# A change to a kernel

A Trainium2 kernel in Tile. Each change is traced through the code before it is run; then its result is given, and at the end why.

## The inputs

From the reference program:

~~~python
kernel_name = 'mk_gnn_preln_d1_gnn_r8_3a1a56'
_drawn_inputs = setup_inputs
def setup_inputs(seed: int=0):
    np.random.seed(seed)
    _w = jnp.asarray
    def _rec_inputs():
        import jax
        import jax.numpy as jnp
        _gk = jax.random.key(seed)
        x = -0.0009044 + 1 * jax.random.normal(jax.random.fold_in(_gk, 1), (12500, 32), jnp.float32)
        src = jax.random.randint(jax.random.fold_in(_gk, 2), (400000,), 0, 12500, jnp.int32)
        dst = jax.random.randint(jax.random.fold_in(_gk, 3), (400000,), 0, 12500, jnp.int32)
        _o = jnp.argsort(dst, stable=True)
        src = src[_o]
        dst = dst[_o]
        edge_attr_32 = 0.000196303 + 1.00016 * jax.random.normal(jax.random.fold_in(_gk, 11), (400000, 32), jnp.float32)
        return (x, src, dst, edge_attr_32)
    x, src, dst, edge_attr_32 = _rec_inputs()
    def _L0_gnn_setup():
        import jax, jax.numpy as jnp
        import numpy as np
        N_NODES = 6250
        N_EDGES = 100000
        X_DIM = 32
        E_DIM = 32
        HID = 64
        OUT = 32
        key = jax.random.key(seed)
        ks = jax.random.split(key, 6)
        x = jax.random.normal(ks[0], (N_NODES, X_DIM), dtype=jnp.float32)
        edge_index = jax.random.randint(ks[1], (2, N_EDGES), 0, N_NODES, dtype=jnp.int64)
        edge_attr = jax.random.normal(ks[2], (N_EDGES, E_DIM), dtype=jnp.float32)
        in_dim = 2 * X_DIM + E_DIM
        W1 = jax.random.normal(ks[3], (in_dim, HID), dtype=jnp.float32) * (1.0 / np.sqrt(in_dim))
        b1 = jnp.zeros((HID,), dtype=jnp.float32)
        W2 = jax.random.normal(ks[4], (HID, OUT), dtype=jnp.float32) * (1.0 / np.sqrt(HID))
        b2 = jnp.zeros((OUT,), dtype=jnp.float32)
        return {'x': x, 'edge_index': edge_index, 'edge_attr': edge_attr, 'W1': W1, 'b1': b1, 'W2': W2, 'b2': b2}
    _L0_gnn_all = _L0_gnn_setup()
    _L0_gnn_in = {k: v for k, v in _L0_gnn_all.items() if k in ('W1', 'b1', 'W2', 'b2')}
    del _L0_gnn_all
    return {'x': x, 'src': src, 'dst': dst, 'edge_attr_32': edge_attr_32, 'L0_gnn_W1': _L0_gnn_in['W1'], 'L0_gnn_b1': _L0_gnn_in['b1'], 'L0_gnn_W2': _L0_gnn_in['W2'], 'L0_gnn_b2': _L0_gnn_in['b2']}
def setup_inputs(seed=0):
    import zlib
    import numpy as np
    out = dict(_drawn_inputs(seed))
    spreads = {'L0_gnn_b1': (0.0, 0.1), 'L0_gnn_b2': (0.0, 0.1)}
    factors = {}
    for name, (base, spread) in spreads.items():
        noise = np.random.default_rng([zlib.crc32(name.encode()), seed]).standard_normal(out[name].shape)
        drawn = base * np.exp(spread * noise) if base else spread * noise
        out[name] = jnp.asarray(drawn.astype(out[name].dtype))
    for name, factor in factors.items():
        out[name] = (out[name] * factor).astype(out[name].dtype)
    return out
~~~

## The kernel

This version passes the check below. Parts that the changes do not touch are left out, as marked.

~~~python
from contextlib import ExitStack
import concourse.bass as bass
import concourse.tile as tile
from concourse import mybir
from concourse.masks import make_identity
from concourse._compat import with_exitstack
F32 = mybir.dt.float32
F32R = mybir.dt.float32r
F16 = mybir.dt.float16
BF16 = mybir.dt.bfloat16
I32 = mybir.dt.int32
AF = mybir.ActivationFunctionType
# ... lines 13 to 15 left out
PSUM = bass.MemoryType.PSUM
# ... lines 17 to 21 left out
P = 128
N = 12500
E = 400000
D = 32
HID = 64
NT = 98
NP = P * NT
NS = 4
W = 32
ROWS = 24
SHIFT = 8
C = 512
J = C // P
K = C // D
HALF = K // 2
NCH = 196
# ... lines 38 to 42 left out
LOAD = 4
A1 = 7
A0 = NT // A1
MM = 4
MMC = range(2, NCH - 2)
# ... lines 48 to 50 left out
SOME = 3
AHEAD = 4
BLOCK = 14
NB = NCH // BLOCK
FIRST = 16
LATE = NCH - 8
PIECE = 2 * A0
GP = 3
HELD = {0: (3, 'b1'), 2: (3, 'b2'), 4: (3, 'b3'), 6: (3, 'n0'), 8: (2, 'ht'), 10: (2, 'tr'), 12: (2, 'ea'), 14: (2, 'of'), 16: (2, 'lv'), 18: (2, 'a2'), 20: (2, 'a3'), 22: (2, 'b0')}
SOON = {(3, 0): 'a0', (3, 6): 'a2', (4, 0): 'a3', (4, 6): 'b0', (5, 0): 'b1', (5, 6): 'b2'}
ROUND = 12582912.0
LOW = 1e30
BY_ACT = range(A1 - 3, A1)
ZERO = 392
WEIGHTS = 6 * HID + D + P + 1
EPS = 1e-5
def ap(t, offset, dims):
    return bass.AP(tensor=t.tensor, offset=t.offset + offset, ap=dims)
@with_exitstack
def gnn_kernel(ctx, tc, x, src, src_mm, src_t, dst, dst_ext, lo, lo_c, ends_b, edge_attr, weights, w1, w2, b2, out):
    nc = tc.nc
    const = ctx.enter_context(tc.tile_pool(name="const", bufs=1))
    dram = ctx.enter_context(tc.tile_pool(name="dram", bufs=1, space=DRAM))
    gathered = ctx.enter_context(tc.tile_pool(name="gathered", bufs=14))
    h_d = dram.tile([NP, D], F32, name="h_d")
    q_d = dram.tile([NP, HID], F32, name="q_d")
    pen_d = dram.tile([EP], BF16, name="pen_d")
    top_d = dram.tile([NP, D], F32, name="top_d")
# ... lines 79 to 81 left out
    src_i = const.tile([P, NCH, K], I32, name="src_i")
    nc.sync.dma_start(src_i[:, :MMC.start].rearrange("p c t -> p (c t)"), src[:, :MMC.start * K])
    xs = const.tile([P, NT, D], F32, name="xs")
    x_rows = x
# ... lines 86 to 116 left out
    w1a = wt[:, 4 * HID:5 * HID]
    w1c = wt[:, 5 * HID:6 * HID]
    w2x = wt[:, 6 * HID:6 * HID + D]
    b2r = wt[:, 6 * HID + D:6 * HID + D + P]
    b1c = wt[:, 6 * HID + D + P:WEIGHTS]
# ... lines 122 to 124 left out
    lane = const.tile([P, 1], F32, name="lane")
    nc.gpsimd.iota(lane, pattern=[[0, 1]], base=0, channel_multiplier=1, allow_small_or_imprecise_dtypes=True)
    sound = const.tile([P, 1], F32, name="sound")
# ... lines 128 to 131 left out
    general_i = const.tile([1, 1], I32, name="general_i")
    late_lo = const.tile([P, NCH - 1 - LATE], F32, name="late_lo")
    def gather(c):
        n = min(K - MM * (c in MMC), (SE - c * C) // D) - (c in MMX)
        parts = []
        for k in range(0, n, SOME):
            parts.append(gathered.tile([P, SOME, D], F32, name="gh"))
            for i in range(min(SOME, n - k)):
                ins = nc.gpsimd.indirect_dma_start(
                    out=parts[-1][:, i, :], out_offset=None, in_=h_d[:, :],
                    in_offset=bass.IndirectOffsetOnAxis(ap=src_i[:, c, k + i:k + i + 1], axis=0))
                hold(c, k + i, ins)
        return parts
    early = ctx.enter_context(tc.tile_pool(name="early", bufs=2))
    raws = []
    def raw_gather(i):
        raws.append(early.tile([P, HALF, D], F32, name="xg", bufs=3))
        for k in range(HALF):
            nc.gpsimd.indirect_dma_start(
                out=raws[i][:, k, :], out_offset=None, in_=x[:, :],
                in_offset=bass.IndirectOffsetOnAxis(ap=src_i[:, i // 2, i % 2 * HALF + k:i % 2 * HALF + k + 1],
                                                    axis=0))
    for i in range(3):
        raw_gather(i)
    early_ps = ctx.enter_context(tc.tile_pool(name="early_ps", bufs=1, space=PSUM))
# ... lines 157 to 168 left out
    def hold(c, i, ins):
        at = HELD.get(i + c % 2 * (K - MM))
        if at and c // 2 - at[0] >= 0:
            waiting.append((ins, (c // 2 - at[0], at[1])))
        if (c, i) in SOON:
            waiting.append((ins, (0, SOON[c, i])))
    waiting = []
    hts = {}
    loaded_b, ats = {}, {}
    def group(out, of, last=None):
        nc.vector.tensor_scalar(out, of, 1.0 / A0, 0.5 / A0 - 0.5, op0=ALU.mult, op1=ALU.add)
        nc.vector.tensor_scalar(out, out, ROUND, None, op0=ALU.add)
        nc.vector.tensor_scalar(out if last is None else last, out, ROUND, None, op0=ALU.subtract)
# ... lines 182 to 192 left out
    def load_key_x(c):
        if c in MMX:
            two = early.tile([P, ZERO], F32R, name="zero", bufs=1)
# ... lines 196 to 199 left out
    def one_hot_x(c):
        if c in MMX:
            key, mask, spaces = extras[c]
            for k in range(0, A1, 2):
                if k:
                    spaces.append(early.tile([P, HALF, D], F32R, name="xg", bufs=3).rearrange("p k d -> p (k d)"))
# ... lines 206 to 221 left out
            hots[c] = early.tile([P, A1, MM * P], F32R, name="hot", bufs=2)
# ... lines 223 to 243 left out
    def tile(c, m):
        if c not in MMC or m == MM and c not in MMX:
            return
        if m == 0:
            mm_rows[c] = early.tile([P, MM, D], F32, name="gm", bufs=6)
        if m < MM:
            hot = [hots[c][:, k, m * P:(m + 1) * P] for k in range(A1)]
            mask, row = masks[c][:, m], mm_rows[c][:, m]
        else:
            _, mask, spaces = extras.pop(c)
            hot = [spaces[k // 2][:, k % 2 * P:(k % 2 + 1) * P] for k in range(A1)]
            row = gh[c][-1][:, SOME - 1]
        po = early_ps.tile([P, C], F32, name="pv", bufs=3)[:, :D * A0]
        for k in range(A1):
            for part in range(2):
                ins = nc.tensor.matmul(po, hot[k], hs[:, part, k].rearrange("p f a -> p (f a)"),
                                 start=(k == 0 and part == 0), stop=(k == A1 - 1 and part == 1))
        if m == 0 and c % 2 == 0:
            passes(c // 2 - 2, "n0", ins)
        passes(c // 2 - 1, "ab"[c % 2] + str(m), ins)
        of_group = po.rearrange("p (f a) -> p f a", a=A0)
        one = early.tile([P, D, A0], F32, name="one", bufs=2)
        nc.vector.tensor_tensor(one, of_group, mask[:, None, :].to_broadcast([P, D, A0]), op=ALU.mult)
        nc.vector.tensor_reduce(row, one, axis=AX.X, op=ALU.max)
    turned = set()
    def to_features(c, part):
        if c >= NCH or (c, part) in turned:
            return
        turned.add((c, part))
        if c not in hts:
            hts[c] = early.tile([P, K, D], F32, name="ht", bufs=4)
        ht = hts[c]
        n = min(K - MM * (c in MMC), (SE - c * C) // D)
        if part < J:
            r = slice(part * SOME, min((part + 1) * SOME, n))
            if r.start < n:
                nc.vector.transpose(ht[:, r].rearrange("p k e -> p (k e)"),
                                    gh[c][part][:, :r.stop - r.start].rearrange("p k f -> p (k f)"))
        elif c in MMC:
            nc.vector.transpose(ht[:, n:].rearrange("p k e -> p (k e)"),
                                mm_rows.pop(c).rearrange("p k f -> p (k f)"))
        else:
            for k in range(J, len(gh[c])):
                r = slice(k * SOME, min((k + 1) * SOME, n))
                nc.vector.transpose(ht[:, r].rearrange("p k e -> p (k e)"),
                                    gh[c][k][:, :r.stop - r.start].rearrange("p k f -> p (k f)"))
            if n < K:
                nc.vector.memset(ht[:, n:], 0.0)
# ... lines 292 to 297 left out
    def make_block(b):
        di, dn, lo_b, hi_b = loaded_b.pop(b)
        at = ats[b] = early.tile([P, NS * BLOCK, J], F32, name="at")
# ... lines 301 to 306 left out
        nc.vector.scalar_tensor_tensor(at, at, 1.0, step, op0=ALU.add, op1=ALU.mult)
        nc.vector.tensor_tensor(wide, hi_b, lo_b, op=ALU.subtract)
        nc.vector.tensor_reduce(bad[:, b, 1:2], wide, axis=AX.X, op=ALU.max)
    with tc.tile_pool(name="nodes", bufs=1) as pool, tc.tile_pool(name="nodes_ps", bufs=2, space=PSUM) as ps:
# ... lines 311 to 319 left out
        shares = [(pool.tile([P, 2, PIECE], F32, name=f"st{k}"), r) for k, r in enumerate(pieces)]
        def total(out, of):
            nc.vector.tensor_reduce(out, of, axis=AX.X, op=ALU.add)
        def norm_1(st, sq, h, of):
            n = of.shape[1]
            total(st[:, 0, :n], of)
            nc.vector.scalar_tensor_tensor(h, st[:, 0, :n, None].to_broadcast([P, n, D]), -1.0 / D, of,
                                           op0=ALU.mult, op1=ALU.add)
            nc.scalar.activation(sq, h, AF.Square)
        def norm_2(st, sq):
            n = sq.shape[1]
            total(st[:, 1, :n], sq)
            nc.scalar.activation(st[:, 0, :n], st[:, 1, :n], AF.Sqrt, scale=1.0 / D, bias=eps)
        def norm_3(st, h):
            n = h.shape[1]
            nc.vector.reciprocal(st[:, 1, :n], st[:, 0, :n])
            nc.vector.scalar_tensor_tensor(h, h, 0.0, st[:, 1, :n, None].to_broadcast([P, n, D]),
                                           op0=ALU.max, op1=ALU.mult)
        raw_st, raw_sq = {}, {}
        def raw_1(i):
            raw_st[i] = early.tile([P, 2, HALF], F32, name="xt", bufs=2)
            if i // 2 not in hts:
                hts[i // 2] = early.tile([P, K, D], F32, name="ht", bufs=4)
            raw_sq[i] = hts[i // 2][:, i % 2 * HALF:(i % 2 + 1) * HALF]
# ... lines 344 to 350 left out
        for k in (0, 1, GP, 2):
            st, r = shares[k]
            norm_1(st, sq[:, r], h[:, r], xs[:, r])
        for st, r in shares:
            norm_2(st, sq[:, r])
        for st, r in shares:
# ... lines 357 to 360 left out
        steps = [[(k, min(4, NT - k)) for k in range(t, min(t + 16, NT), 4)] for t in range(0, NT, 16)]
        hts_q = []
        def q_transpose(i):
            fours = steps[i]
            rows = fours[0][1] * D
            hp = ps.tile([P, 4, P], F32, name="hp")
            for j, (k, n) in enumerate(fours):
                nc.tensor.transpose(hp[:n * D, j], h[:, k:k + n].rearrange("p t f -> p (t f)"), ident)
            hts_q.append(pool.tile([P, 4, P], F32, name="hq", bufs=2))
            nc.vector.tensor_copy(hts_q[i][:rows, :len(fours)], hp[:rows, :len(fours)])
        def q_multiply(i):
            fours = steps[i]
            qs = pool.tile([P, 16, HID], F32, name="qs", bufs=4)
            for j in range(0, len(fours), 2):
                two = fours[j:j + 2]
                pp = ps.tile([P, 8, HID], F32, name="pp", bufs=2)
                for m, (k, n) in enumerate(two):
                    nc.tensor.matmul(pp[:, 4 * m:4 * m + n].rearrange("p t o -> p (t o)"), hts_q[i][:n * D, j + m],
                                     wq[:n * D, :n * HID], start=True, stop=True)
                k, n = two[0][0] - fours[0][0], sum(n for _, n in two)
                nc.scalar.activation(qs[:, k:k + n], pp[:, :n], AF.Copy)
            k, n = fours[0][0], sum(n for _, n in fours)
            nc.sync.dma_start(q_v[:, k:k + n], qs[:, :n])
        def parts_of(k):
            r = pieces[k]
            g = slice(r.start // A0, r.stop // A0)
            return [h[:, r].rearrange("p (g a) f -> p g a f", a=A0)] + \
                [hs[:, part, g].rearrange("p g f a -> p g a f") for part in range(2)]
        def split_1(k):
            hr, h1, _ = parts_of(k)
            nc.scalar.activation(h1, hr, AF.Copy)
        def split_2(k):
            hr, h1, h2 = parts_of(k)
            nc.vector.tensor_tensor(h2, hr, h1, op=ALU.subtract)
# ... lines 395 to 399 left out
        group(key, sp, key16)
        nc.sync.dma_start(key_d.rearrange("(p e) -> p e", p=P), key16)
        load_keys(MMC.start, nc.sync)
        de = pool.tile([P, EP // P + 1], I32, name="de")
# ... lines 404 to 423 left out
        nc.vector.tensor_tensor(late_lo, start[:, 0:1].to_broadcast([P, NCH - 1 - LATE]), lo_w[:, LATE:NCH - 1],
                                op=ALU.subtract)
        nc.vector.tensor_tensor(below, start[:, None, :].to_broadcast([P, NCH // 2, 2]), lo_w.rearrange("p (c x) -> p c x", x=2)[:, :, 0:1]
                                .to_broadcast([P, NCH // 2, 2]), op=ALU.subtract)
        pen = pool.tile([P, EP // P], BF16, name="pen")
        for k in range(0, EP // P, EP // P // 4):
            r = slice(k, k + EP // P // 4)
            nc.vector.tensor_tensor(pen[:, r], de[:, k + 1:k + 1 + EP // P // 4], de[:, r], op=ALU.not_equal)
            nc.scalar.activation(pen[:, r], pen[:, r], AF.Copy, scale=-LOW)
        nc.sync.dma_start(pen_d.rearrange("(p e) -> p e", p=P), pen)
    ea_v = edge_attr.rearrange("s f e -> (s f) e")
    with tc.tile_pool(name="edges", bufs=3) as pool, tc.tile_pool(name="edges_ps", bufs=1, space=PSUM) as ps:
        loaded = {}
        wide = {}
        windows = {}
        ofs = {}
        bases = {}
        banks = {}
        fetched, spans = {}, {}
        late_x = {}
        late = {}
        edges = {}
        q_two = ap(q_d, 0, [[HID, NP - SHIFT], [SHIFT * HID, 2], [1, HID]])
        def load_edges(c):
            if c < NCH:
                n = min(LOAD, NCH - c) * C
                edges[c] = pool.tile([P, LOAD * C], F32, name="ea", bufs=2)
                nc.sync.dma_start(edges[c][:, :n], ea_v[:, c * C:c * C + n])
        def load_wide(t, of, c, n, queue):
            if c:
                queue.dma_start(t[:, :n], ap(of[0], of[1] + c * C, [[S, NS], [0, D], [1, n]]))
            else:
                for s in range(NS):
                    queue.dma_start(t[s * D:(s + 1) * D, :n], ap(of[0], of[1] + s * S, [[0, D], [1, n]]))
        def load(c, queue=nc.scalar):
            if c % LOAD == 0:
                n = min(LOAD, NCH - c) * C
                if c not in edges:
                    load_edges(c)
                ea = edges.pop(c)
                db = pool.tile([P, LOAD * C], I32, name="db", bufs=2)
                pb = pool.tile([P, LOAD * C], BF16, name="pb", bufs=2)
                if c:
                    load_wide(db, (dst_ext, 1), c, n, queue)
                    load_wide(pb, (pen_d, 0), c, n, queue)
                wide[c] = db, pb
                for k in range(c, min(c + LOAD, NCH)):
                    loaded[k] = [t[:, (k - c) * C:(k - c + 1) * C] for t in (ea, db, pb)]
            if c % 2 == 0:
                _, base = nc.values_load_multi_w_load_instructions(
                    lo_i[0:1, c:c + 2], engines=[SP], min_val=0, max_val=N,
                    skip_runtime_bounds_check_because="dst is a node, or N where the host pads")
                for k in range(2):
                    bases[c + k] = base[k * NS:(k + 1) * NS]
# ... lines 478 to 490 stand in the diff
                nc.scalar.activation(spans[c // 2], fetched.pop(c // 2), AF.Copy)
# ... lines 492 to 499 stand in the diff
            return last
        def blocks(c):
            return min(J, -(-(SE - c * C) // P))
        def leave_1(c, sm):
            px = early_ps.tile([P, C], F32, name="pv", bufs=3).rearrange("p (j q) -> p j q", j=J)
            n = blocks(c)
            for j in range(n):
                passes(c // 2 + 1, "tr", nc.tensor.transpose(px[:, j, :], sm[:, j * P:(j + 1) * P], ident))
            so = pool.tile([P, J, P], F32, name="so", bufs=2)
            nc.vector.tensor_tensor(so[:, :n], px[:, :n], b2r[:, None, :].to_broadcast([P, n, P]), op=ALU.add)
            return so
        def leave_2(c, sos, last):
            n = 1 + (c < NCH - 2)
            pw = early_ps.tile([P, C], F32, name="pv", bufs=3)[:, :n * 2 * D]
            for x in range(2):
                to = x % n * 2 * D
                for j in range(blocks(c + x)):
                    for g in range(2):
                        ins = nc.tensor.matmul(pw[g * 2 * W:(g + 1) * 2 * W, to:to + 2 * D],
                                         last[x][:, j, 2 * g:2 * g + 2].rearrange("p s w -> p (s w)"),
                                         sos[x][:, j, g * 2 * D:(g + 1) * 2 * D], start=(j == 0 and x < n),
# ... lines 521 to 532 stand in the diff
            for x in range(2):
# ... lines 534 to 541 stand in the diff
        def rows_of(i, r, spaces):
# ... lines 543 to 562 stand in the diff
            nc.gpsimd.indirect_dma_start(
                out=ew, out_offset=None, in_=out[:, :],
                in_offset=bass.IndirectOffsetOnAxis(ap=at[:, NCH - 2 - LATE:], axis=0))
# ... lines 566 to 581 stand in the diff
            return ins
        def edges_into(c):
            if c < NCH:
                two = [ps.tile([P, 2, C], F32, name=f"ph{k}") for k in range(NS // 2)]
                ph = [two[s // 2][:, s % 2] for s in range(NS)]
                banks[c] = two
                passes(c // 2 - 1, "ea", into_ph(ph, [(w1c, loaded[c + x][0]) for x in range(2)], True, False))
                return ph
        def windows_into(c, ph):
# ... lines 591 to 596 stand in the diff
        for c in range(2, AHEAD):
            load(c)
        load_wide(wide[0][1], (pen_d, 0), 0, LOAD * C, nc.sync)
        one_hots_act(3)
        tile(2, 0)
        raw_1(3)
        one_hots(3, 0, 2)
        tile(2, 1)
        raw_2(3)
        one_hots(3, 2, BY_ACT.start)
        mask_of(3)
        raw_3(3)
        tile(2, 2)
        make_block(0)
        tile(2, 3)
        for c in range(2):
            window_hots(c)
        nc.scalar.dma_start(ap(top_d, 0, [[NT * D, P], [ZERO, NT * D // ZERO], [1, ZERO]]),
                            zero[:, None, :].to_broadcast([P, NT * D // ZERO, ZERO]))
        tile(3, 0)
        ph = edges_into(0)
        for k in range(2, 4):
            gh[k] = gather(k)
        for k in range(J):
            to_features(2, k)
        to_features(2, J)
        tile(3, 1)
        to_features(3, 0)
        tile(3, 2)
        windows_into(0, ph)
        for k in range(2, 4):
# ... lines 628 to 634 stand in the diff
            for k in range(c + AHEAD, min(c + AHEAD + 2, NCH)):
                load(k)
            b_next = (c + 3 * AHEAD) // BLOCK
            if c % LOAD and b_next < NB and b_next not in ats and b_next not in loaded_b:
# ... lines 639 to 695 stand in the diff
                tile(a, 2)
            if c:
                to_features(a, 2)
                tile(a, 3)
            one_hots_act(a + 2)
            load_keys(a + KEYS)
            load_key_x(b + 2)
            if c:
# ... lines 704 to 719 stand in the diff
            one_hots(a + 2, 2, BY_ACT.start)
            mask_of(a + 2)
            one_hot_x(b)
# ... lines 723 to 736 stand in the diff
            if (c + 4) % BLOCK == 0 and (c + 4) // BLOCK < NB:
                make_block((c + 4) // BLOCK)
# ... lines 739 to 753 stand in the diff
            if c == (NB - 1) * BLOCK + 2:
                bp = early_ps.tile([P, C], F32, name="pv", bufs=3)[:, 0:1]
                nc.tensor.matmul(bp, ones_p, worst, start=True, stop=True)
                nc.vector.tensor_copy(general_i, bp[0:1])
                nc.vector.tensor_scalar(sound, bp, 1.0, 1.0, op0=ALU.min, op1=ALU.subtract)
                late_i, late_o = late_rows()
            if c == (NB - 1) * BLOCK:
                nc.vector.tensor_scalar(bad[:, :NB, 1], bad[:, :NB, 1], float(ROWS), None, op0=ALU.is_ge)
                own = lo_i.rearrange("p (c x) s -> p c x s", x=2)
                half = NCH // 4
                for k in range(2):
                    r = slice(k * half, (k + 1) * half)
                    gap = early.tile([P, NS * BLOCK, J], F32, name="step", bufs=1).rearrange("p a b -> p (a b)")
                    gap = gap[0:1, :half * NS].rearrange("p (c s) -> p c s", s=NS)
                    nc.vector.tensor_tensor(gap, own[:, r, 1], own[:, r, 0], op=ALU.subtract)
                    nc.vector.tensor_scalar(gap, gap, float(SHIFT), None, op0=ALU.is_lt)
                    nc.vector.tensor_reduce(bad[0:1, NB + 3, k:k + 1], gap, axis=AX.XY, op=ALU.max)
                    n = half - k
                    nc.vector.tensor_tensor(gap[:, :n], own[:, r.start + 1:r.start + 1 + n, 0], own[:, r.start:r.start + n, 0],
                                            op=ALU.subtract)
                    nc.vector.tensor_scalar(gap[:, :n], gap[:, :n], float(SHIFT + W - 1), None, op0=ALU.is_gt)
                    nc.vector.tensor_reduce(bad[0:1, NB + 4, k:k + 1], gap[:, :n], axis=AX.XY, op=ALU.max)
                near = bad[0:1, NB:NB + 3].rearrange("p a b -> p (a b)")
                for k, of in enumerate(((NCH - 3, 0), (NCH - 2, LATE))):
                    nc.vector.tensor_tensor(near[:, k * (NS - 1):(k + 1) * (NS - 1)], lo_i[:, of[0], :NS - 1],
                                            lo_i[:, of[1], 1:], op=ALU.subtract)
                nc.vector.tensor_scalar(near, near, float(-W), None, op0=ALU.is_gt)
                worst = pool.tile([P, 1], F32, name="worst", bufs=1)
                nc.vector.tensor_reduce(worst, bad, axis=AX.XY, op=ALU.max)
        for ins, at in waiting:
            if at not in passed:
# ... lines 785 to 796 stand in the diff
        with tc.If(flag > 0):
            with tc.tile_pool(name="general", bufs=1) as gp, tc.tile_pool(name="general_ps", bufs=1, space=PSUM) as ps:
                acc_v = acc_d.rearrange("(p t) f -> p (t f)", p=P)
                nc.vector.memset(acc, 0.0)
                nc.sync.dma_start(acc_v, acc.rearrange("p t f -> p (t f)"))
                lower = gp.tile([P, P], F32, name="lower")
                nc.gpsimd.iota(lower, pattern=[[-1, P]], base=0, channel_multiplier=1,
                               allow_small_or_imprecise_dtypes=True)
                nc.vector.tensor_scalar(lower, lower, 0.0, None, op0=ALU.is_gt)
                w1f = gp.tile([3 * D, HID], F32, name="w1f")
                nc.sync.dma_start(w1f, w1)
                w2f = gp.tile([HID + 1, D], F32, name="w2f")
                nc.sync.dma_start(w2f[:HID], w2)
                nc.sync.dma_start(w2f[HID:], b2[None, :])
                hid = gp.tile([HID + 1, P], F32, name="hid1")
                nc.vector.memset(hid[HID:], 1.0)
                dst_t = dst_ext[1:1 + EP].rearrange("(s t p) -> s t p", s=NS, p=P)
                ea_t = edge_attr.rearrange("s f (t p) -> s t f p", p=P)
                with tc.For_i(0, TS, 1) as i:
                    for s in range(NS):
                        d_ap = dst_t[s, bass.ds(i, 1), :]
                        dc = gp.tile([P, 1], I32, name="dc")
                        dr = gp.tile([P, P], I32, name="dr")
                        sc = gp.tile([P, 1], I32, name="sc")
                        nc.sync.dma_start(dc, d_ap.rearrange("o p -> p o"))
                        nc.sync.dma_start(dr, d_ap.to_broadcast([P, P]))
                        nc.sync.dma_start(sc, src_t[s, bass.ds(i, 1), :].rearrange("o p -> p o"))
                        xg = gp.tile([P, 2 * D], F32, name="xg")
                        for k, idx in ((0, sc), (1, dc)):
                            nc.gpsimd.indirect_dma_start(
                                out=xg[:, k * D:(k + 1) * D], out_offset=None, in_=h_d[:, :],
                                in_offset=bass.IndirectOffsetOnAxis(ap=idx[:, :1], axis=0))
                        xt = gp.tile([3 * D, P], F32, name="xt")
                        nc.sync.dma_start(xt[2 * D:], ea_t[s, bass.ds(i, 1)].rearrange("o f p -> (o f) p"))
                        pg = ps.tile([2 * D, P], F32, name="pg")
                        nc.tensor.transpose(pg, xg, ident)
                        nc.vector.tensor_copy(xt[:2 * D], pg)
                        p1 = ps.tile([HID, P], F32, name="p1")
                        nc.tensor.matmul(p1, w1f, xt, start=True, stop=True)
                        nc.scalar.activation(hid[:HID], p1, AF.Relu, bias=b1c[:HID])
                        p2 = ps.tile([P, D], F32, name="p2")
                        nc.tensor.matmul(p2, hid, w2f, start=True, stop=True)
# ... lines 839 to 847 left out
                        nc.vector.tensor_tensor(sb, sb, eq[:, :, None].to_broadcast([P, P, D]), op=ALU.mult)
                        top = gp.tile([P, D], F32, name="top")
                        nc.vector.tensor_reduce(top, sb.rearrange("p j f -> p f j"), axis=AX.X, op=ALU.max)
                        nc.vector.tensor_tensor(eq, eq, lower, op=ALU.mult)
                        rep = gp.tile([P, 1], F32, name="rep")
                        nc.vector.tensor_reduce(rep, eq, axis=AX.X, op=ALU.max)
                        nc.vector.scalar_tensor_tensor(rep, rep, float(NP), dcf, op0=ALU.mult, op1=ALU.add)
                        to = gp.tile([P, 1], I32, name="to")
                        nc.vector.tensor_copy(to, rep)
                        old = gp.tile([P, D], F32, name="old")
                        nc.gpsimd.indirect_dma_start(
                            out=old, out_offset=None, in_=acc_d[:, :],
                            in_offset=bass.IndirectOffsetOnAxis(ap=dc[:, :1], axis=0))
                        nc.vector.tensor_tensor(top, top, old, op=ALU.max)
                        nc.gpsimd.indirect_dma_start(
                            out=acc_d[:, :], out_offset=bass.IndirectOffsetOnAxis(ap=to[:, :1], axis=0),
                            in_=top, in_offset=None, bounds_check=NP - 1, oob_is_err=False)
                nc.sync.dma_start(acc.rearrange("p t f -> p (t f)"), acc_v)
                nc.scalar.dma_start(part, h_v)
                nc.vector.tensor_tensor(acc, acc, part, op=ALU.max)
                nc.vector.tensor_tensor(acc, acc, xs, op=ALU.add)
                nc.sync.dma_start(out_v, acc)
def kernel(x, src, dst, edge_attr_32, L0_gnn_W1, L0_gnn_b1, L0_gnn_W2, L0_gnn_b2):
# ... lines 871 to 873 left out
    x, src, dst, ea = (np.asarray(a) for a in (x, src, dst, edge_attr_32))
    xp = np.zeros((NP, D), x.dtype)
    xp[:N] = x
    def stripes(a, fill):
# ... lines 878 to 880 left out
    sp = stripes(src, 0)
    dp = stripes(dst, N)
    dn = np.full((NS, S), N, dst.dtype)
    dn[:, :SE - 1] = dp[:, 1:SE]
    dn[:, SE - 1] = NP
    ep = stripes(ea, 0)
    sc = np.ascontiguousarray(sp.reshape(NS, NCH, K, D).transpose(1, 2, 0, 3).reshape(NCH, K, P))
    sm = np.concatenate([sc[MMC.start:MMC.stop, K - MM:].reshape(-1),
                         sc[MMX.start:MMX.stop:MMX.step, K - MM - 1].reshape(-1)])
    w1, w2 = np.asarray(L0_gnn_W1), np.asarray(L0_gnn_W2)
    wt = np.zeros((P, WEIGHTS), w1.dtype)
    for a in range(4):
        g = slice(a * D, (a + 1) * D)
        wt[g, a * HID:(a + 1) * HID] = w1[D:2 * D]
        wt[g, 4 * HID:5 * HID] = w1[:D]
        wt[g, 5 * HID:6 * HID] = w1[2 * D:]
        wt[:, 6 * HID + (1 + a) * D:6 * HID + (2 + a) * D] = np.asarray(L0_gnn_b2)
    for a in range(2):
        g = slice(a * HID, (a + 1) * HID)
        wt[g, 6 * HID:6 * HID + D] = w2
        wt[g, WEIGHTS - 1] = np.asarray(L0_gnn_b1)
    arrays = {
        "x": xp,
        "src": np.ascontiguousarray(sc.transpose(2, 0, 1).reshape(P, NCH * K)),
        "src_mm": np.ascontiguousarray(sm.reshape(P, TILES + len(MMX))),
        "src_t": sp.reshape(NS, TS, P),
        "dst": np.ascontiguousarray(np.stack([a.reshape(NS, NB, BLOCK, J, P) for a in (dp, dn)])
                                    .transpose(5, 2, 0, 1, 3, 4).reshape(P, NB, 2, NS * BLOCK, J)),
        "dst_ext": np.concatenate([np.full(1, N, dst.dtype), dp.reshape(-1)]),
        "lo": np.ascontiguousarray(dp[:, ::C]),
        "lo_c": np.ascontiguousarray(dp[:, ::C].T),
        "ends": np.ascontiguousarray(np.stack([dp[:, np.minimum(np.arange(0, S, C), (NCH - 2) * C)], dp[:, np.minimum(np.arange(C, S + 1, C), SE) - 1]])
# ... lines 913 to 920 left out
    args = [
        nc.dram_tensor(f"in_{name}", a.shape, mybir.dt.from_np(a.dtype), kind="ExternalInput").ap()
        for name, a in arrays.items()
    ]
    args.append(nc.dram_tensor("out_0", (NP, D), F32, kind="ExternalOutput").ap())
# ... lines 926 to 929 left out
~~~

## The check

Each version is built for the chip and then run in the instruction-level simulator with its race detector on. The run must end, and the outputs must be finite and agree with the reference within bounds. A version can fail by a data race, a semaphore race, a deadlock, NaN or inf, wrong values, a read of memory that it has not written, or a refusal by the build. The simulator fills memory that was never written with NaN and refuses most reads of bytes that still belong to an earlier tile. Tile gives a tile its slot at its first write; tiles of one tag take their slots in the order in which the code first writes them, while other ready work may be reordered; a deadlock over slots is found when the kernel is built.

## Change 1, to the kernel above

~~~diff
--- before.py
+++ after.py
@@ -478,13 +478,16 @@
                 fetched[c // 2] = pool.tile([P, 2, HID], F32, name="qf", bufs=3)
                 for s in range(NS):
                     nc.sync.dma_start(fetched[c // 2][s * W:(s + 1) * W], q_two[bass.ds(bases[c][s], W)])
-            if LATE <= c < NCH - 1:
-                if c % 2 == 0:
-                    late_x[c] = pool.tile([P, 2, 2, D], F32, name="xw", bufs=4)
+            windows[c] = bases.pop(c)
+        def late_load(c, x, k):
+            if c not in late_x:
+                late_x[c] = pool.tile([P, 2, 2, D], F32, name="xw", bufs=4)
+            for i, t in enumerate((x_rows, h_d)[:1 + (c < NCH - 2)]):
+                nc.sync.dma_start(late_x[c][k * W:(k + 1) * W, i, x, :], t[bass.ds(windows[c + x][k], W), :])
+        def late_loads(c):
+            for x in range(1 + (c < NCH - 2)):
                 for k in range(NS):
-                    for i, t in enumerate((x_rows, h_d)):
-                        nc.sync.dma_start(late_x[c - c % 2][k * W:(k + 1) * W, i, c % 2, :], t[bass.ds(bases[c][k], W), :])
-            windows[c] = bases.pop(c)
+                    late_load(c, x, k)
         def window_hots(c):
             if c % 2 == 0:
                 spans[c // 2] = pool.tile([P, 2, HID], F32, name="qw", bufs=2)
@@ -492,8 +495,9 @@
             of = ofs[c] = pool.tile([P, C], F32, name="of", bufs=3)
             nc.scalar.activation(of, loaded[c][1], AF.Square, bias=below[:, c // 2, c % 2:c % 2 + 1])
             nc.scalar.activation(of, of, AF.Relu, bias=ones, scale=-1.0)
-        def lasts(c):
-            last = pool.tile([P, J, NS, W], F32, name="last", bufs=2)
+        def lasts(c, last=None):
+            if last is None:
+                last = pool.tile([P, J, NS, W], F32, name="last", bufs=2)
             at = ats[c // BLOCK].rearrange("p (s c) j -> p s c j", s=NS)[:, :, c % BLOCK].rearrange("p s j -> p j s")
             nc.vector.tensor_tensor(last, count_ps[:, None, None, :].to_broadcast([P, J, NS, W]),
                                     at[:, :, :, None].to_broadcast([P, J, NS, W]), op=ALU.is_equal)
@@ -521,12 +525,7 @@
                                          stop=(j == blocks(c + x) - 1 and x >= 2 - n))
             passes(c // 2 + 1, "lv", ins)
             if c >= LATE:
-                late[c] = ow = pool.tile([P, 2, D], F32, name="ow", bufs=4)
-                pw = pw.rearrange("p (x k f) -> p x k f", k=2, f=D)
-                for s in range(NS):
-                    g = slice(s * W, (s + 1) * W)
-                    nc.vector.tensor_tensor(ow[g, :n], pw[g, :, s % 2], late_x[c][g, 1, :n], op=ALU.max)
-                nc.vector.tensor_tensor(ow[:, :n], ow[:, :n], late_x[c][:, 0, :n], op=ALU.add)
+                late[c] = pw.rearrange("p (x k f) -> p x k f", k=2, f=D)
                 return
             wo = pool.tile([P, 4 * D], F32, name="wo")
             nc.scalar.activation(wo, pw, AF.Copy)
@@ -534,8 +533,28 @@
                 base = windows.pop(c + x)
                 for s in range(NS):
                     g = slice(s * W, s * W + ROWS)
-                    nc.sync.dma_start(top_d[bass.ds(base[s], ROWS), :],
-                                      wo[g, (2 * x + s % 2) * D:(2 * x + s % 2 + 1) * D])
+                    ins = nc.sync.dma_start(top_d[bass.ds(base[s], ROWS), :],
+                                            wo[g, (2 * x + s % 2) * D:(2 * x + s % 2 + 1) * D])
+                    if c == LATE - 2:
+                        apart(ins, "stripes", before.get(s))
+                        before[s] = ins
+                        late_load(LATE, x, s)
+        before = {}
+        def apart(ins, group, after=None):
+            tc.declare_no_dep(ins.ins, group=group, keep=[after.ins] if after is not None else [],
+                              reason="the rows of two stripes, or of two late windows, are not the same")
+            tc.add_to_no_dep_group(group, ins.ins)
+        def late_rows_of(c):
+            pw, n = late[c], 1 + (c < NCH - 2)
+            late[c] = ow = pool.tile([P, 2, D], F32, name="ow", bufs=4)
+            for s in range(NS):
+                g = slice(s * W, (s + 1) * W)
+                nc.vector.tensor_tensor(ow[g, :n], pw[g, :, s % 2], late_x[c][g, 2 - n, :n],
+                                        op=ALU.max if n == 2 else ALU.add)
+            if n == 2:
+                nc.vector.tensor_tensor(ow[:, :n], ow[:, :n], late_x[c][:, 0, :n], op=ALU.add)
+            else:
+                nc.vector.tensor_tensor(ow[:, 0], ow[:, 0], ew, op=ALU.max)
         top_v = top_d.rearrange("(p t) f -> p t f", p=P)
         out_v = out.rearrange("(p t) f -> p t f", p=P)
         shares = {}
@@ -543,20 +562,24 @@
             shares[i] = r, [t.rearrange("p (t f) -> p t f", f=D)[:, :r.stop - r.start] for t in spaces]
             for t, of in zip(shares[i][1], (top_v, h_v)):
                 nc.sync.dma_start(t, of[:, r])
-        def finish_1(i):
-            t, of_h = shares[i][1]
+        def finish(i):
+            r, (t, of_h) = shares.pop(i)
             nc.vector.tensor_tensor(t, t, of_h, op=ALU.max)
-        def finish_2(i):
-            r, (t, _) = shares.pop(i)
-            nc.gpsimd.tensor_tensor(t, t, xs[:, r], op=ALU.add)
+            nc.vector.tensor_tensor(t, t, xs[:, r], op=ALU.add)
             nc.sync.dma_start(out_v[:, r], t)
         def late_rows():
-            at = pool.tile([P, NCH - 1 - LATE], I32, name="late_i", bufs=1)
+            k = NCH - 1 - LATE
+            at = pool.tile([P, k], I32, name="late_i", bufs=1)
             nc.vector.tensor_scalar(at, late_lo, -1.0, None, op0=ALU.mult)
-            to = pool.tile([P, NCH - 1 - LATE], I32, name="late_o", bufs=1)
-            near = pool.tile([P, NCH - 1 - LATE], F32, name="near", bufs=1)
+            to = pool.tile([P, k], I32, name="late_o", bufs=1)
+            near = pool.tile([P, k], F32, name="near", bufs=1)
+            other = pool.tile([P, k], F32, name="other", bufs=1)
+            nc.vector.memset(other[:, k - 1:], 0.0)
+            nc.vector.tensor_tensor(other[:, :k - 1], late_lo[:, :k - 1], late_lo[:, 1:], op=ALU.subtract)
+            nc.vector.tensor_scalar(other[:, :k - 1], other[:, :k - 1], start[:, 0:1], 0.0, op0=ALU.add, op1=ALU.is_le)
             nc.vector.tensor_scalar(near, late_lo, lane, None, op0=ALU.add)
-            nc.vector.tensor_scalar(to, near, sound, lane, op0=ALU.mult, op1=ALU.add)
+            nc.vector.tensor_scalar(near, near, sound, lane, op0=ALU.mult, op1=ALU.add)
+            nc.vector.scalar_tensor_tensor(to, other, float(NP), near, op0=ALU.mult, op1=ALU.add)
             return at, to
         def rows_next(at):
             ew = pool.tile([P, D], F32, name="ew", bufs=1)
@@ -566,16 +589,14 @@
             return ew
         def late_out(c):
             ow = late.pop(c)
-            n = 1 + (c < NCH - 2)
-            k = c - LATE
-            if n == 1:
-                nc.vector.tensor_tensor(ow[:, 0], ow[:, 0], ew, op=ALU.max)
-            for x in range(n):
-                nc.gpsimd.indirect_dma_start(
-                    out=out[:, :], out_offset=bass.IndirectOffsetOnAxis(ap=late_o[:, k + x:k + x + 1], axis=0),
-                    in_=ow[:, x, :], in_offset=None)
-        def into_ph(ph, pairs, start, stop):
-            for s in range(NS):
+            for x in range(1 + (c < NCH - 2)):
+                k = c - LATE + x
+                nc.gpsimd.memset(idle, 0.0)
+                apart(nc.gpsimd.indirect_dma_start(
+                    out=out[:, :], out_offset=bass.IndirectOffsetOnAxis(ap=late_o[:, k:k + 1], axis=0),
+                    in_=ow[:, x, :], in_offset=None, bounds_check=NP - 1, oob_is_err=False), "late")
+        def into_ph(ph, pairs, start, stop, stripes=range(NS)):
+            for s in stripes:
                 g = slice(s * D, (s + 1) * D)
                 for x, (w, e) in enumerate(pairs):
                     ins = nc.tensor.matmul(ph[s][x * HID:(x + 1) * HID], w[g], e[g], start=start, stop=stop)
@@ -591,6 +612,30 @@
             if c < NCH:
                 passes(c // 2 - 1, "of", into_ph(ph, [(spans[c // 2][:, x], ofs.pop(c + x)) for x in range(2)],
                                                  False, False))
+        def relu(c):
+            hid = []
+            for of in banks.pop(c):
+                two = pool.tile([P, 2, C], F32, name="hid", bufs=2)
+                nc.scalar.activation(two, of, AF.Relu, bias=b1c)
+                hid += [two[:, k] for k in range(2)]
+            return hid
+        def second_layer(hid):
+            pv = [early_ps.tile([P, C], F32, name="pv", bufs=3) for x in range(2)]
+            for s in range(NS):
+                for x in range(2):
+                    g = slice(x * HID, (x + 1) * HID)
+                    nc.tensor.matmul(pv[x][s * D:(s + 1) * D], w2x[g], hid[s][g], start=True, stop=True)
+            return pv
+        def scan(c, pv, before):
+            found = []
+            for x in range(2):
+                if found:
+                    before = found[-1]
+                found.append(pool.tile([P, C], F32, name="sm", bufs=3))
+                n = blocks(c + x) * P
+                nc.vector.tensor_tensor_scan(found[-1][:, :n], loaded.pop(c + x)[2][:, :n], pv[x][:, :n],
+                                             -LOW if before is None else before[:, C - 1:C], op0=ALU.add, op1=ALU.max)
+            return found
         for c in range(2):
             load(c)
         load_wide(wide[0][0], (dst_ext, 1), 0, LOAD * C, nc.sync)
@@ -628,7 +673,7 @@
             window_hots(k)
         sm = None
         sms = []
-        for c in range(0, NCH, 2):
+        for c in range(0, NCH - 4, 2):
             a, b = c + 2, c + 3
             if c % LOAD:
                 load_edges(c + LOAD // 2 + AHEAD)
@@ -639,57 +684,37 @@
                 load_block(b_next)
             ht = [hts.pop(c + x).rearrange("p k e -> p (k e)") for x in range(2)]
             passes(c // 2, "ht", into_ph(ph, [(w1a, ht[x]) for x in range(2)], False, True))
-            hid = []
-            for of in banks.pop(c):
-                two = pool.tile([P, 2, C], F32, name="hid", bufs=2)
-                nc.scalar.activation(two, of, AF.Relu, bias=b1c)
-                hid += [two[:, k] for k in range(2)]
-            if c == NCH - 2:
-                flag = nc.values_load(general_i[0:1, 0:1], min_val=0, max_val=P)
+            hid = relu(c)
             if c:
                 one_hots_act(b)
                 one_hots(b, 0, 2)
             so = [leave_1(c - 2 + x, sms[x]) for x in range(2)] if c else []
-            if a == NCH - 2:
-                for k in (a, b):
-                    for part in range(J + 1):
-                        to_features(k, part)
             if c:
                 tile(a, 1)
-                if a < NCH - 2:
-                    to_features(a, 1)
+                to_features(a, 1)
             else:
                 tile(b, 3)
             ph = edges_into(a)
-            pv = [early_ps.tile([P, C], F32, name="pv", bufs=3) for x in range(2)]
-            for s in range(NS):
-                for x in range(2):
-                    g = slice(x * HID, (x + 1) * HID)
-                    nc.tensor.matmul(pv[x][s * D:(s + 1) * D], w2x[g], hid[s][g], start=True, stop=True)
+            pv = second_layer(hid)
             windows_into(a, ph)
-            def scan():
-                before, found = sm, []
-                for x in range(2):
-                    if found:
-                        before = found[-1]
-                    found.append(pool.tile([P, C], F32, name="sm", bufs=3))
-                    n = blocks(c + x) * P
-                    nc.vector.tensor_tensor_scan(found[-1][:, :n], loaded.pop(c + x)[2][:, :n], pv[x][:, :n],
-                                                 -LOW if before is None else before[:, C - 1:C], op0=ALU.add, op1=ALU.max)
-                return found
-            if c >= NCH - 4:
-                sms = scan()
-            if c and c < NCH - 2:
+            if c:
                 leave_2(c - 2, so, last)
-            if c == NCH - 4:
-                ew = rows_next(late_i)
-                late_out(LATE)
-                late_out(LATE + 2)
-            if c < NCH - 4:
-                sms = scan()
+            if c > LATE:
+                late_rows_of(c - 2)
+            if c == LATE:
+                db = pool.tile([P, LOAD * C], I32, name="db", bufs=2).bitcast(F32)
+                ea = pool.tile([P, LOAD * C], F32, name="ea", bufs=2)
+                old = src_i[:, MMC.start:LATE - 4].rearrange("p c t -> p (c t)").bitcast(F32)
+                half, n = LOAD * C // 2, (NT - 64) * D
+                rows_of(0, slice(0, 32), [db[:, :half], db[:, half:]])
+                rows_of(1, slice(32, 64), [ea[:, :half], ea[:, half:]])
+                rows_of(2, slice(64, NT), [old[:, :n], old[:, n:2 * n]])
+            if c == LATE + 2:
+                for k in range(c, NCH, 2):
+                    late_loads(k)
+            sms = scan(c, pv, sm)
             sm = sms[-1]
-            if c < NCH - 2:
-                last = [lasts(c + x) for x in range(2)]
+            last = [lasts(c + x) for x in range(2)]
             if c:
                 one_hots(b, 2, BY_ACT.start)
                 mask_of(b)
@@ -704,16 +729,13 @@
                 to_features(a, 3)
                 to_features(a, J)
             if c == LATE + 2:
-                hot = early.tile([P, A1, MM * P], F32R, name="hot", bufs=2).rearrange("p k e -> p (k e)").bitcast(F32)
-                n = (NT - 64) * D
-                rows_of(2, slice(64, NT), [hot[:, :n], hot[:, n:2 * n]])
-                finish_1(0)
+                finish(1)
             if c:
                 tile(b, 0)
                 to_features(b, 0)
             one_hots(a + 2, 0, 2)
             if c == LATE + 2:
-                finish_1(1)
+                finish(2)
             if c:
                 tile(b, 1)
             to_features(b, 1)
@@ -723,14 +745,10 @@
             if c:
                 tile(b, 2)
             to_features(b, 2)
-            if c == LATE:
-                half = LOAD * C // 2
-                db = pool.tile([P, LOAD * C], I32, name="db", bufs=2).bitcast(F32)
-                ea = pool.tile([P, LOAD * C], F32, name="ea", bufs=2)
-                rows_of(0, slice(0, 32), [db[:, :half], db[:, half:]])
-                rows_of(1, slice(32, 64), [ea[:, :half], ea[:, half:]])
             if c == LATE + 2:
-                finish_1(2)
+                lasts_2 = early.tile([P, A1, MM * P], F32R, name="hot", bufs=2).rearrange("p k e -> p (k e)").bitcast(F32)
+                lasts_2 = lasts_2[:, :4 * C].rearrange("p (x j s w) -> p x j s w", x=4, j=J, s=NS)
+                lasts_2 = [lasts(a + x, lasts_2[:, x]) for x in range(4)]
             if c == 2 * AHEAD:
                 places(FIRST, len(MMC))
                 places_x()
@@ -739,15 +757,13 @@
             for k in range(a + 2, min(a + 4, NCH)):
                 gh[k] = gather(k)
                 window_hots(k)
-            if c == LATE + 2:
-                nc.gpsimd.drain()
-                for i in range(3):
-                    finish_2(i)
             if c:
                 tile(b, 3)
             tile(b, MM)
             to_features(b, 3)
             to_features(b, J)
+            if c == LATE:
+                finish(0)
             tile(a + 2, 0)
             if a + 2 < NCH - 2:
                 to_features(a + 2, 0)
@@ -785,12 +801,46 @@
                 continue
             tc.add_manual_dep(ins.ins, passed[at].ins.name,
                               mybir.DependencyInfo(mybir.DependencyClass.Sync, mybir.DependencyReason.DATA))
-        leave_2(NCH - 4, so, last)
-        late_out(NCH - 4)
-        so = [leave_1(NCH - 2 + x, sms[x]) for x in range(2)]
-        last = [lasts(NCH - 2 + x) for x in range(2)]
-        leave_2(NCH - 2, so, last)
-        late_out(NCH - 2)
+        c = NCH - 4
+        idle = pool.tile([P, 1], F32, name="idle", bufs=1)
+        ew = rows_next(late_i)
+        late_out(LATE)
+        ht = [hts.pop(c + x).rearrange("p k e -> p (k e)") for x in range(2)]
+        into_ph(ph, [(w1a, ht[x]) for x in range(2)], False, True)
+        for x in range(2):
+            for part in range(J + 1):
+                to_features(c + 2 + x, part)
+        hid = relu(c)
+        so = [leave_1(c - 2 + x, sms[x]) for x in range(2)]
+        two = [ps.tile([P, 2, C], F32, name=f"ph{k}") for k in range(NS // 2)]
+        ph = [two[s // 2][:, s % 2] for s in range(NS)]
+        banks[c + 2] = two
+        ht = [hts.pop(c + 2 + x).rearrange("p k e -> p (k e)") for x in range(2)]
+        edge = [loaded[c + 2 + x][0] for x in range(2)]
+        of = [ofs.pop(c + 2 + x) for x in range(2)]
+        def first_layer(stripes):
+            into_ph(ph, [(w1c, edge[x]) for x in range(2)], True, False, stripes)
+            into_ph(ph, [(spans[c // 2 + 1][:, x], of[x]) for x in range(2)], False, False, stripes)
+            into_ph(ph, [(w1a, ht[x]) for x in range(2)], False, True, stripes)
+        first_layer(range(2))
+        pv = second_layer(hid)
+        sms = scan(c, pv, sm)
+        first_layer(range(2, NS))
+        leave_2(c - 2, so, last)
+        hid = relu(c + 2)
+        so = [leave_1(c + x, sms[x]) for x in range(2)]
+        pv = second_layer(hid)
+        late_rows_of(c - 2)
+        late_out(c - 2)
+        leave_2(c, so, lasts_2[:2])
+        sms = scan(c + 2, pv, sms[-1])
+        so = [leave_1(c + 2 + x, sms[x]) for x in range(2)]
+        leave_2(c + 2, so, lasts_2[2:])
+        late_rows_of(c)
+        late_out(c)
+        late_rows_of(c + 2)
+        late_out(c + 2)
+        flag = nc.values_load(general_i[0:1, 0:1], min_val=0, max_val=P)
     with tc.tile_pool(name="out", bufs=1) as pool:
         acc = pool.tile([P, NT, D], F32, name="acc")
         part = pool.tile([P, NT, D], F32, name="part")
~~~

### Trace

1. The hunks, in the diff's order.
   - `load` loses its late part. `late_load(c, x, k)` and `late_loads(c)` now fill `xw` tiles [P, 2, 2, D], bufs=4, through `windows`.
   - `lasts` takes an optional space.
   - `leave_2` stores the PSUM view `pw` in `late[c]`. For c == 186 it also calls `apart` and `late_load(LATE, x, s)`.
   - `late_rows_of` is new. It reads `pw`, `late_x` and `ew`, and writes `ow` (bufs=4).
   - `finish` merges the two halves and moves the add to the vector engine.
   - `late_rows` gains `other`. `late_out` gains a memset, a bounds check and a no-dependency group. `into_ph` gains `stripes`.
   - `relu` and `second_layer` become functions, and `scan` moves out of the loop.
   - The main loop stops at NCH-4, so its last trip is c = 190. The spaces for `rows_of` move, and `lasts_2` sits in a `hot` slot.
   - The tail is written out for c = 192 and 194.

2. Constants: NCH = 196, LATE = 188, MMC = 2..193. The loop runs c = 0, 2, ..., 190. In the last trip a = 192 and b = 193.

3. Are the windows present when `late_load` reads them? `windows[c] = bases.pop(c)` runs in `load(c)`, and trip c loads c+4 and c+5. Trip 184 loads 188 and 189, and trip 190 loads 194 and 195 near its start. `late_load(LATE, ...)` runs in `leave_2(186)`, called in trip 188. `late_loads(k)` for k = 190, 192, 194 runs in trip 190 after its loads. `windows.pop` is reached only for c < LATE, because of the `return` above it. The windows are there.

4. What does each `xw` tile hold? The write is `late_x[c][k * W:(k + 1) * W, i, x, :]` for `i, t in enumerate((x_rows, h_d)[:1 + (c < NCH - 2)])`. So i = 0 is x and i = 1 is h.
   - For c = 188, 190, 192 the slice is [:2], so both planes are written for x = 0 and 1.
   - For c = 194, `c < NCH - 2` is 194 < 194, which is false, and the slice is [:1]. Only plane 0 is written, and only for x = 0.
   - Four tiles on four buffers means no slot is reused, so tile 194 has no earlier `xw` tile whose data it could inherit.

5. What does `late_rows_of` read? The line is `late_x[c][g, 2 - n, :n]` with `op=ALU.max if n == 2 else ALU.add`, where n = 1 + (c < NCH - 2).
   - For n = 2 the plane is 0, which is x, with max. Then comes `late_x[c][:, 0, :n]` with add. The result is max(pw, x) + x. The removed code computed max with plane 1 (h) and then added plane 0, that is max(pw, h) + x. `finish` still does max with `of_h` and then adds `xs`. So rows of windows 188 to 193 come out wrong wherever x and h differ in that max.
   - For n = 1 (c = 194) the plane is 1, with add. Step 4 shows plane 1 of tile 194 is never written, so this reads 32 floats on each of 128 partitions that no instruction filled.

6. Could another line write plane 1 of tile 194? `late_x` is written only in `late_load`. It is called from `leave_2` with LATE only, and from `late_loads`, whose calls for c = 194 pass through the same [:1] slice. No printed line fills it. The read is reached on every schedule by `late_rows_of(c + 2)` at the tail, with c = 192.

7. What is in those bytes? The `edges` pool opens after the `nodes` pool closes, so its space may be space that `nodes` tiles used before. In that case the bytes still belong to an earlier tile and the read is refused. If the slot lies on untouched space, NaN enters `ow`, which is then maxed with `ew` and scattered to `out`. Both are a read of memory not written by this tile.

8. Is there an earlier stop in the tail over `pv` slots (3)? The order of first writes is px190, px191, pv192 twice, pw190, px192, px193, pv194 twice, pw192, the px of chunk 194, pw194.
   - pw190 stays live until `late_rows_of(190)`, which comes after `second_layer(194)` in the code. For its data it waits only for pw190 and for `late_x[190]`, neither of which depends on pv194. The px slots are freed by the `so` adds that precede it.
   - pw192 is live with the two pv194 tiles, three in all. `scan(194)` frees two before the last px. No cycle shows.

9. Other tags.
   - `ph`: `relu(192)` reads both banks before the new `ph0` and `ph1` are written.
   - `hid`: two tiles, read by `second_layer(192)` before `relu(194)`.
   - `so`: read by `leave_2(190)` before `leave_1(192)` writes anew.
   - `sm`: three slots. `leave_1(190)` reads its two before `scan(192)` needs a further slot.
   - `hot`: `lasts_2` is a third use, and it waits for `tile(192, 3)`, emitted earlier in the trip. 4*C = 2048 floats fit in 7*512 = 3584.

10. The spaces of `rows_of` in trip 188. The third `ea` tile needs the 188 group's tile, whose last reader is `edges_into(190)`, emitted before it in the same trip. The extra `db` tile needs the 188 group's `db`, whose last readers are `window_hots(190)` and `window_hots(191)` in trip 186. `old` takes 182*16 = 2912 words of `src_i` and uses 2*34*32 = 2176; the gathers of chunks below 184 are already issued, and these are tracked reads. This closes.

11. Legality of the faulty line. `pw` is the one PSUM input, `late_x` and `ow` are in SBUF, and every start partition is s*32. The plane index 1 is inside the shape [P, 2, 2, D]. So the builder has no plain ground to refuse it, and the fault must show at run time.

12. The scatters of `late_out` are in a no-dependency group "late". `other` sends rows shared by neighbouring windows past NP-1, and `oob_is_err=False` drops them. The same treatment on "stripes" keeps the previous trip's x per stripe through `before`. How the group treats accesses outside it cannot be settled from the printed lines; its name and reason confine it to its members.

13. Weighing. The index `2 - n` is certain on every schedule. It gives wrong values for the n = 2 windows, seen only when the outputs are compared. It also reads an unwritten plane for c = 194, met while running. The forecast is a read of memory this tile never wrote, with NaN as the next likeliest name for the same fault and wrong values behind it.

Verdict before the run: it reads memory that it has not written, or goes out of bounds (chance of passing: 3 in 100).

### Result

The version read memory that it had not written, or went out of bounds.

~~~text
RuntimeError: Attempt to read data for sbuf tensor xw_38742 (id: 4623) accessed memory that's uninitialized
~~~

## Trying a fix

Steps 4, 5 and 7 found this fault: the `xw` tensor in the message, most likely the tile of c = 194, is read through `2 - n` at the unwritten plane 1. `n - 1` supplies h for n = 2 and x for n = 1, which also cures the wrong operand of c = 188 to 192.

~~~diff
--- before.py
+++ after.py
@@ -550,5 +550,5 @@
             for s in range(NS):
                 g = slice(s * W, (s + 1) * W)
-                nc.vector.tensor_tensor(ow[g, :n], pw[g, :, s % 2], late_x[c][g, 2 - n, :n],
+                nc.vector.tensor_tensor(ow[g, :n], pw[g, :, s % 2], late_x[c][g, n - 1, :n],
                                         op=ALU.max if n == 2 else ALU.add)
             if n == 2:
~~~

Windows 188 to 193 become max(pw, h) + x, from two written planes. Window 194 becomes pw + x, then the maximum with `ew`, whose gathered row of `out` already carries h + x. The patch adds no tile and no instruction. What remains is a fault that the stop hid, mainly the unordered scatters of the group "late" or values where neighbouring windows share rows; the code read gives no ground to expect either. Chance of passing: 88 in 100.

The patched version passed the check.

The run confirms that the read of `xw` is now of written data and that the outputs agree within bounds; it was not run on a chip. The patch cures the fault in the one line that picks the plane. It gives up no part of the change: the h load for c = 194 stays dropped. The run tested the scatters of the group "late" only together with the rest.

## Why change 1 failed

The message gives the rule: for most reads, a tile may be read only where it was written. The code adds a second one, since each plane must also hold the operand that its operation needs. Before the change `load` filled both planes for every late window, and `leave_2` read them by the fixed indices 1 and 0. A chip would be harmed (not run): windows 188 to 193 get wrong values, and window 194 adds whatever the bytes hold.

The trace in hindsight. The forecast before the run was right. Steps 4 to 6 decided it.

Step 7 was a guess about where the slot lies. Its "NaN enters `ow`" did not happen: the simulator stopped at the read and reported uninitialized memory. The other branch, bytes of an earlier tile, is not what the message says.

Step 8's "the px of chunk 194" is short by one: `leave_1(c + 2 + x, sms[x]) for x in range(2)` writes px194 and px195. `scan` frees two `pv` slots for them, so its conclusion stands. Step 12's "the previous trip's x" is wrong too: `before` is filled only in `leave_2(186)`, so the store kept for x = 1 is the x = 0 store of the same stripe in the same trip.

The wrong plane for windows 188 to 193 in step 5 is a second fault behind the same index, hidden by the stop and absent from the patched version. The patched version, with the same tail, settles the doubts of steps 8 to 12 as far as the check goes.

To carry over. When a load is narrowed so that the last tile fills fewer planes, evaluate the reader's plane index for each case against the planes actually written, and check that each index selects the intended operand.
